# A change to a kernel

A Trainium2 kernel in Tile for eight cores. Each change is traced through the code before it is run; then its result is given, and at the end why.

## The inputs

From the reference program:

~~~python
kernel_name = 'mk_recurrent_d1_jaxref_r8_98e8c6'
~~~

The reference program's inputs, by name, type and shape, before any split over the cores:

~~~text
L0_attn_hidden_states: bfloat16 [8, 512, 128]
L0_attn_in_proj_w: bfloat16 [512, 128]
L0_attn_conv_w: bfloat16 [256, 32, 4]
L0_attn_conv_b: bfloat16 [256]
L0_attn_ln_g: bfloat16 [256]
L0_attn_ln_b: bfloat16 [256]
L0_attn_fc_w: bfloat16 [128, 256]
L0_attn_fc_b: bfloat16 [128]
L0_attn_cproj_w: bfloat16 [256, 128]
L0_attn_cproj_b: bfloat16 [256]
L0_attn_out_w: bfloat16 [128, 256]
L0_ffn_ln1_w: bfloat16 [128]
L0_ffn_ln1_b: bfloat16 [128]
L0_ffn_w_qkv: bfloat16 [128, 384]
L0_ffn_w_proj: bfloat16 [128, 128]
L0_ffn_ln2_w: bfloat16 [128]
L0_ffn_ln2_b: bfloat16 [128]
L0_ffn_gate_w: bfloat16 [128, 8]
L0_ffn_gate_b: bfloat16 [8]
L0_ffn_w1: bfloat16 [8, 128, 512]
L0_ffn_w2: bfloat16 [8, 512, 128]
~~~

## The kernel

This version passes the check below.

~~~python
import concourse.bass as bass
from concourse import mybir
F32 = mybir.dt.float32
BF = mybir.dt.bfloat16
I32 = mybir.dt.int32
AF = mybir.ActivationFunctionType
ALU = mybir.AluOpType
AX = mybir.AxisListType
ET = mybir.EngineType
EPS = 1e-5
SHIFT = 40.0
SCALE = 1.0 / (8.0 ** 0.5)
def input_shard_spec():
    return {"L0_attn_hidden_states": (("core_a", "core_b", "hbm"), None, None)}
def kernel(tc, ins, outs):
    nc = tc.nc
    out = outs[0]
    V, S, P, T = nc.vector, nc.scalar, nc.gpsimd, nc.tensor
    x_d = ins["L0_attn_hidden_states"]
    with tc.sbuf_pool(name="cst", bufs=1) as cst, tc.sbuf_pool(name="wk", bufs=2) as wk, \
         tc.sbuf_pool(name="pp", bufs=10) as pp, tc.psum_pool(name="ps", bufs=1) as ps:
        def sring(dt=F32):
            return ps.tile([128, 512], dt, name="sr", tag="sr", bufs=5)
        def misc(dt=F32):
            return ps.tile([128, 512], dt, name="ms", tag="ms", bufs=2)
        def cT(shape, dt, name):
            return cst.tile(shape, dt, name=name)
        region = tc.manual_schedule(engines={ET.PE, ET.Activation, ET.DVE, ET.Pool})
        region.__enter__()
        xt = cT([128, 4, 128], BF, "xt")
        nc.sync.dma_start(out=xt[:], in_=x_d[0].rearrange("(p t) d -> p t d", t=4))
        wqkv = cT([128, 384], BF, "wqkv")
        nc.scalar.dma_start(out=wqkv[:], in_=ins["L0_ffn_w_qkv"][:, :])
        rows1 = cT([2, 128], BF, "rows1")
        nc.sync.dma_start(out=rows1[0:1, :], in_=ins["L0_ffn_ln1_w"][:].unsqueeze(0))
        nc.sync.dma_start(out=rows1[1:2, :], in_=ins["L0_ffn_ln1_b"][:].unsqueeze(0))
        wprj_b = cT([128, 128], BF, "wprj_b")
        nc.sync.dma_start(out=wprj_b[:], in_=ins["L0_ffn_w_proj"][:, :])
        inw = cT([128, 4, 128], BF, "inw")
        nc.sync.dma_start(out=inw[:], in_=ins["L0_attn_in_proj_w"].rearrange("(c p) d -> p c d", p=128))
        rows = cT([11, 128], BF, "rows")
        for r, k in ((0, "L0_attn_ln_g"), (2, "L0_attn_ln_b"), (4, "L0_attn_conv_b"), (6, "L0_attn_cproj_b")):
            nc.sync.dma_start(out=rows[r:r + 2, :], in_=ins[k][:].rearrange("(c p) -> c p", c=2))
        nc.sync.dma_start(out=rows[8:9, :], in_=ins["L0_attn_fc_b"][:].unsqueeze(0))
        nc.sync.dma_start(out=rows[9:10, :], in_=ins["L0_ffn_ln2_w"][:].unsqueeze(0))
        nc.sync.dma_start(out=rows[10:11, :], in_=ins["L0_ffn_ln2_b"][:].unsqueeze(0))
        cvw = cT([128, 2, 32, 4], BF, "cvw")
        nc.sync.dma_start(out=cvw[:], in_=ins["L0_attn_conv_w"].rearrange("(c p) i k -> p c i k", p=128))
        gw_b = cT([128, 8], BF, "gw_b")
        nc.sync.dma_start(out=gw_b[:], in_=ins["L0_ffn_gate_w"][:, :])
        gb_b = cT([128, 8], BF, "gb_b")
        nc.sync.dma_start(out=gb_b[:], in_=ins["L0_ffn_gate_b"][:].partition_broadcast(128))
        l2w_b = cT([128, 128], BF, "l2w_b")
        nc.sync.dma_start(out=l2w_b[:], in_=ins["L0_ffn_ln2_w"][:].partition_broadcast(128))
        l2b_b = cT([128, 128], BF, "l2b_b")
        nc.sync.dma_start(out=l2b_b[:], in_=ins["L0_ffn_ln2_b"][:].partition_broadcast(128))
        fcw = cT([128, 256], BF, "fcw")
        nc.sync.dma_start(out=fcw[:], in_=ins["L0_attn_fc_w"][:, :])
        cpw = cT([128, 2, 128], BF, "cpw")
        nc.sync.dma_start(out=cpw[:], in_=ins["L0_attn_cproj_w"].rearrange("(c p) d -> p c d", p=128))
        ouw = cT([128, 256], BF, "ouw")
        nc.sync.dma_start(out=ouw[:], in_=ins["L0_attn_out_w"][:, :])
        w1 = cT([128, 8, 512], BF, "w1")
        nc.sync.dma_start(out=w1[:], in_=ins["L0_ffn_w1"].rearrange("e d h -> d e h"))
        w2 = cT([128, 4, 8, 128], BF, "w2")
        for i in range(4):
            nc.sync.dma_start(out=w2[:, i], in_=ins["L0_ffn_w2"][:, i * 128:(i + 1) * 128, :].rearrange("e p d -> p e d"))
        wz = cT([128, 512], BF, "wz")
        V.memset(wz[:], 0.0)
        sq0 = cT([128, 8], F32, "sq0")
        V.memset(sq0[:, 0:1], 1.0)
        S.activation(sq0[:, 1:2], sq0[:, 0:1], AF.Sqrt)
        pd = misc()
        for _ in range(13):
            T.matmul(pd[:], lhsT=wz[:, 0:128], rhs=wz[:], start=True, stop=True)
        io = cT([128, 128], I32, "io")
        P.iota(io[:], pattern=[[1, 128]], base=0, channel_multiplier=-1)
        pi = cT([128, 1], I32, "pi")
        P.iota(pi[:], pattern=[[1, 1]], base=0, channel_multiplier=1)
        rev = cT([128, 8], F32, "rev")
        P.iota(rev[:], pattern=[[-1, 8]], base=8, channel_multiplier=0, allow_small_or_imprecise_dtypes=True)
        vaug = cT([128, 4, 16, 32], F32, "vaug")
        P.memset(vaug[:], 1.0)
        cvA = cT([128, 2, 4, 128], BF, "cvA")
        idf = cT([128, 128], F32, "idf")
        V.tensor_scalar(idf[:], io[:], 0.0, None, op0=ALU.is_equal)
        idb = cT([128, 128], BF, "idb")
        V.tensor_copy(idb[:], idf[:])
        lq_i = cT([128, 1], I32, "lq_i")
        lk_i = cT([128, 1], I32, "lk_i")
        V.tensor_scalar(lq_i[:], pi[:], 3, 1, op0=ALU.logical_shift_right, op1=ALU.bitwise_and)
        V.tensor_scalar(lk_i[:], pi[:], 4, 1, op0=ALU.logical_shift_right, op1=ALU.bitwise_and)
        nlq = cT([128, 1], F32, "nlq")
        nlk = cT([128, 1], F32, "nlk")
        V.tensor_scalar(nlq[:], lq_i[:], -1.0, None, op0=ALU.mult)
        V.tensor_scalar(nlk[:], lk_i[:], -1.0, None, op0=ALU.mult)
        nsh = cT([128, 1], F32, "nsh")
        V.memset(nsh[:], -SHIFT)
        onb = cT([128, 128], BF, "onb")
        V.memset(onb[:], 1.0 / 256.0)
        on1 = cT([128, 128], BF, "on1")
        V.memset(on1[:], 1.0)
        st = cT([128, 4, 6], F32, "st")
        mv = cT([128, 4, 2], F32, "mv")
        for t in range(4):
            V.bn_stats(st[:, t], xt[:, t])
        for t in range(4):
            V.bn_aggr(mv[:, t], st[:, t])
        vv = cT([128, 2, 4], F32, "vv")
        V.tensor_scalar(vv[:, 0], mv[:, :, 1], 1.0 + EPS, EPS * EPS, op0=ALU.mult, op1=ALU.add)
        V.tensor_scalar(vv[:, 1], mv[:, :, 1], EPS, None, op0=ALU.add)
        sv = cT([128, 2, 4], F32, "sv")
        S.activation(sv[:], vv[:], AF.Sqrt)
        wqd = cT([128, 16, 4, 8], BF, "wqd")
        wkd = cT([128, 16, 4, 8], BF, "wkd")
        V.tensor_copy(wkd[:], wqkv[:, 128:256].rearrange("p (h i) -> p h i", i=8).unsqueeze(2).to_broadcast([128, 16, 4, 8]))
        rs = cT([128, 2, 4], F32, "rs")
        V.reciprocal(rs[:], sv[:])
        S.activation(sq0[:, 2:3], sq0[:, 0:1], AF.Exp)
        s1, r0 = rs[:, 0], rs[:, 1]
        xh = cT([128, 4, 128], F32, "xh")
        xn = cT([128, 4, 128], F32, "xn")
        xnb = cT([128, 4, 128], BF, "xnb")
        for t in range(4):
            V.tensor_scalar(xh[:, t], xt[:, t], mv[:, t, 0:1], s1[:, t:t + 1], op0=ALU.subtract, op1=ALU.mult)
        for t in range(4):
            P.tensor_scalar(xn[:, t], xt[:, t], mv[:, t, 0:1], r0[:, t:t + 1], op0=ALU.subtract, op1=ALU.mult)
        P.tensor_copy(xnb[:], xn[:])
        V.tensor_copy(wqd[:], wqkv[:, 0:128].rearrange("p (h i) -> p h i", i=8).unsqueeze(2).to_broadcast([128, 16, 4, 8]))
        pc = sring(BF)
        T.transpose(pc[:, 0:2], rows1[:], idb[0:2, 0:2])
        c1 = cT([128, 2], F32, "c1")
        V.tensor_copy(c1[:], pc[:, 0:2])
        t1f = cT([128, 512], F32, "t1f")
        t1h = cT([128, 512], BF, "t1h")
        t1l = cT([128, 512], BF, "t1l")
        for hf in range(2):
            pt = misc()
            for t in range(2):
                T.transpose(pt[:, t * 128:(t + 1) * 128], xh[:, 2 * hf + t], idf[:])
            hs_ = slice(256 * hf, 256 * hf + 256)
            S.activation(t1h[:, hs_], pt[:, 0:256], AF.Identity, bias=c1[:, 1:2], scale=c1[:, 0:1])
            V.tensor_scalar(t1f[:, hs_], pt[:, 0:256], c1[:, 0:1], c1[:, 1:2], op0=ALU.mult, op1=ALU.add)
            V.tensor_tensor(t1l[:, hs_], t1f[:, hs_], t1h[:, hs_], op=ALU.subtract)
        qT = cT([128, 4, 512], BF, "qT")
        kT = cT([128, 4, 512], BF, "kT")
        def qk_mm(g):
            r = []
            for w in (wkd, wqd):
                pq = sring() if g == 0 else misc()
                wg = w[:, 4 * g:4 * g + 4].rearrange("p h c i -> p (h c i)")
                T.matmul(pq[:], lhsT=wg, rhs=t1h[:], start=True, stop=False)
                T.matmul(pq[:], lhsT=wg, rhs=t1l[:], start=False, stop=True)
                r.append(pq)
            return r
        def qk_ev(g, r):
            for pq, dst, nl in ((r[0], kT, nlk), (r[1], qT, nlq)):
                hb = wk.tile([128, 512], BF, name="hb")
                S.activation(hb[:], pq[:], AF.Copy)
                V.scalar_tensor_tensor(dst[:, g], hb[:], nl[:], pq[:], op0=ALU.mult, op1=ALU.add)
        def s_quad(t, g):
            sp = [sring() for _ in range(4)]
            for kb in range(4):
                for j in range(4):
                    T.matmul(sp[j][:, kb * 128:(kb + 1) * 128],
                             lhsT=kT[32 * j:32 * j + 32, g, kb * 128:(kb + 1) * 128],
                             rhs=qT[32 * j:32 * j + 32, g, t * 128:(t + 1) * 128], start=True, stop=True)
            return sp
        def exps(sp):
            pe = []
            for j in range(4):
                p = pp.tile([128, 512], F32, name="pexp")
                S.activation(p[:], sp[j][:], AF.Exp, bias=nsh[:], scale=SCALE)
                pe.append(p)
            return pe
        def pvs(acc, g, pe):
            for kb in range(4):
                for j in range(4):
                    T.matmul(acc[32 * j:32 * j + 32, g], lhsT=vaug[:, kb, 4 * g + j, :],
                             rhs=pe[j][:, kb * 128:(kb + 1) * 128], start=kb == 0, stop=kb == 3,
                             tile_position=(0, 32 * j))
        gw = cT([128, 8], F32, "gw")
        gb = cT([128, 8], F32, "gb")
        wprj = cT([128, 128], F32, "wprj")
        l2w = cT([128, 128], F32, "l2w")
        l2b = cT([128, 128], F32, "l2b")
        cols = cT([128, 11], F32, "cols")
        sden = cT([128, 4, 16], F32, "sden")
        x1 = [cT([128, 128], F32, f"x1_{t}") for t in range(4)]
        oh = [cT([128, 8], F32, f"oh_{t}") for t in range(4)]
        xm = [cT([128, 8, 128], BF, f"xm_{t}") for t in range(4)]
        pre = [cT([128, 512], BF, f"pre_{t}") for t in range(4)]
        ost = cT([128, 4, 128], BF, "ost")
        sh = cT([128, 4, 128], F32, "sh")
        def newton1(var, nm, eps):
            v = wk.tile([128, 1], F32, name="nv" + nm)
            V.tensor_scalar(v[:], var, eps, None, op0=ALU.add)
            yi = wk.tile([128, 1], I32, name="ni" + nm)
            V.tensor_scalar(yi[:], v[:].bitcast(I32), 1, None, op0=ALU.logical_shift_right)
            y = wk.tile([128, 1], F32, name="ny" + nm)
            V.tensor_scalar(y[:].bitcast(I32), yi[:], -1.0, float(0x5F376908), op0=ALU.mult, op1=ALU.add)
            h = wk.tile([128, 1], F32, name="nh" + nm)
            V.tensor_scalar(h[:], v[:], -0.5, None, op0=ALU.mult)
            a = wk.tile([128, 1], F32, name="na" + nm)
            for c in (1.5008789, 1.5000006):
                V.scalar_tensor_tensor(a[:], y[:], h[:], y[:], op0=ALU.mult, op1=ALU.mult)
                V.scalar_tensor_tensor(y[:], a[:], c, y[:], op0=ALU.add, op1=ALU.mult)
            return y
        def chain(t, acc):
            yT = wk.tile([128, 4, 128], F32, name="yT")
            V.tensor_copy(yT[:], acc[:])
            yield
            py = misc()
            for g in range(4):
                T.transpose(py[:, g * 128:(g + 1) * 128], yT[:, g], idf[:])
            pyv = py[:].rearrange("p (h c) -> p h c", c=32)
            rc = wk.tile([128, 16], F32, name="rc")
            V.reciprocal(rc[:], pyv[:, :, 8])
            yn = wk.tile([128, 16, 8], F32, name="yn")
            V.tensor_tensor(yn[:], pyv[:, :, 0:8], rc[:].unsqueeze(2).to_broadcast([128, 16, 8]), op=ALU.mult)
            V.tensor_copy(sden[:, t], pyv[:, :, 8])
            yield
            pz = misc()
            T.transpose(pz[:, 0:128], yn[:].rearrange("p h i -> p (h i)"), idf[:])
            ynT = wk.tile([128, 128], F32, name="ynT")
            V.tensor_copy(ynT[:], pz[:, 0:128])
            yield
            po = misc()
            T.matmul(po[:, 0:128], lhsT=ynT[:], rhs=wprj[:], start=True, stop=True)
            V.tensor_tensor(x1[t][:], po[:, 0:128], xn[:, t], op=ALU.add)
            st2 = wk.tile([128, 6], F32, name="st2")
            V.bn_stats(st2[:], x1[t][:])
            mv2 = wk.tile([128, 2], F32, name="mv2")
            V.bn_aggr(mv2[:], st2[:])
            r2 = newton1(mv2[:, 1:2], "2", EPS)
            z = wk.tile([128, 128], F32, name="z")
            V.tensor_scalar(z[:], x1[t][:], mv2[:, 0:1], r2[:], op0=ALU.subtract, op1=ALU.mult)
            t2a = wk.tile([128, 128], F32, name="t2a")
            P.tensor_tensor(out=t2a[:], in0=z[:], in1=l2w[:], op=ALU.mult)
            t2b = wk.tile([128, 128], BF, name="t2b")
            P.tensor_tensor(out=t2b[:], in0=t2a[:], in1=l2b[:], op=ALU.add)
            yield
            yield
            pg = misc()
            T.transpose(pg[:, 0:128], z[:], idf[:])
            t2T = wk.tile([128, 128], F32, name="t2T")
            V.tensor_scalar(t2T[:], pg[:, 0:128], cols[:, 9:10], cols[:, 10:11], op0=ALU.mult, op1=ALU.add)
            yield
            pl = misc()
            T.matmul(pl[:, 0:8], lhsT=t2T[:], rhs=gw[:], start=True, stop=True)
            lg = wk.tile([128, 8], F32, name="lg")
            V.tensor_tensor(lg[:], pl[:, 0:8], gb[:], op=ALU.add)
            mx = wk.tile([128, 1], F32, name="mx")
            V.reduce_max(mx[:], lg[:], axis=AX.X)
            cand = wk.tile([128, 8], F32, name="cand")
            V.scalar_tensor_tensor(cand[:], lg[:], mx[:], rev[:], op0=ALU.is_equal, op1=ALU.mult)
            mx2 = wk.tile([128, 1], F32, name="mx2")
            V.reduce_max(mx2[:], cand[:], axis=AX.X)
            V.tensor_scalar(oh[t][:], cand[:], mx2[:], None, op0=ALU.is_equal)
            D = wk.tile([128, 8, 128], BF, name="D")
            for e in range(8):
                V.tensor_scalar(D[:, e], idb[:], oh[t][:, e:e + 1], None, op0=ALU.mult)
            yield
            yield
            for hf in range(2):
                px = misc()
                T.matmul(px[:], lhsT=t2b[:], rhs=D[:, 4 * hf:4 * hf + 4].rearrange("p e q -> p (e q)"), start=True, stop=True)
                if hf:
                    S.activation(xm[t][:, 4:8].rearrange("p e q -> p (e q)"), px[:], AF.Copy)
                else:
                    V.tensor_copy(xm[t][:, 0:4].rearrange("p e q -> p (e q)"), px[:])
                yield
        def moe_w1(t, fused):
            ph = misc()
            for i in range(4):
                for e in range(8):
                    T.matmul(ph[:, i * 128:(i + 1) * 128], lhsT=w1[:, e, i * 128:(i + 1) * 128], rhs=xm[t][:, e], start=e == 0, stop=e == 7)
                if i < 3:
                    yield
            if fused:
                S.activation(pre[t][:], ph[:], AF.Gelu_apprx_tanh)
            else:
                V.tensor_copy(pre[t][:], ph[:])
            yield
        def moe_gelu(t):
            S.activation(pre[t][:], pre[t][:], AF.Gelu_apprx_tanh)
        def moe_w2(t):
            sel = wk.tile([128, 8, 128], BF, name="sel")
            for hf in range(2):
                py = misc()
                for i in range(4):
                    T.matmul(py[:], lhsT=pre[t][:, i * 128:(i + 1) * 128], rhs=w2[:, i, 4 * hf:4 * hf + 4].rearrange("p e d -> p (e d)"), start=i == 0, stop=i == 3)
                if hf:
                    V.tensor_tensor(sel[:, 4:8], py[:].rearrange("p (e d) -> p e d", e=4),
                                    oh[t][:, 4:8].unsqueeze(2).to_broadcast([128, 4, 128]), op=ALU.mult)
                else:
                    for e in range(4):
                        S.activation(sel[:, e], py[:, e * 128:(e + 1) * 128], AF.Copy, scale=oh[t][:, e:e + 1])
                yield
            pf = misc()
            for e in range(8):
                T.matmul(pf[:, 0:128], lhsT=idb[:], rhs=sel[:, e], start=e == 0, stop=e == 7)
            f = wk.tile([128, 128], F32, name="f")
            V.tensor_tensor(f[:], pf[:, 0:128], x1[t][:], op=ALU.add)
            yield
            tf = wk.tile([128, 128], F32, name="tf")
            S.activation(tf[:], f[:], AF.Tanh, scale=0.5)
            fs = wk.tile([128, 128], F32, name="fs")
            P.tensor_tensor(out=fs[:], in0=f[:], in1=sh[:, t], op=ALU.mult)
            gg = wk.tile([128, 128], F32, name="gg")
            V.scalar_tensor_tensor(gg[:], tf[:], 1.0, fs[:], op0=ALU.add, op1=ALU.mult)
            V.tensor_tensor(ost[:, t], gg[:], xt[:, t], op=ALU.add)
            yield
        def sbranch():
            P.memset(cvA[:], 0.0)
            pT = misc(BF)
            T.transpose(pT[:, 0:11], rows[:], idb[0:11, 0:11])
            V.tensor_copy(cols[:], pT[:, 0:11])
            P.tensor_copy(wprj[:], wprj_b[:])
            P.tensor_copy(gw[:], gw_b[:])
            P.tensor_copy(gb[:], gb_b[:])
            P.tensor_copy(l2w[:], l2w_b[:])
            P.tensor_copy(l2b[:], l2b_b[:])
            yield
            pT = misc(BF)
            for c in range(4):
                T.transpose(pT[:, c * 128:(c + 1) * 128], inw[:, c], idb[:])
            inT = cT([128, 512], BF, "inT")
            V.tensor_copy(inT[:], pT[:])
            for c in range(2):
                for gg in range(4):
                    pr = slice(32 * gg, 32 * gg + 32)
                    P.tensor_copy(cvA[pr, c, :, 32 * gg:32 * gg + 32], cvw[pr, c].rearrange("p i k -> p k i"))
            yield
            pT = misc(BF)
            for t in range(4):
                T.transpose(pT[:, t * 128:(t + 1) * 128], xnb[:, t], idb[:])
            xnT = cT([128, 512], BF, "xnT")
            V.tensor_copy(xnT[:].rearrange("d (p t) -> d t p", t=4), pT[:].rearrange("d (t p) -> d t p", t=4))
            yield
            cvT = cT([128, 2, 4, 128], BF, "cvT")
            for c in range(2):
                pT = misc(BF)
                for k in range(4):
                    T.transpose(pT[:, k * 128:(k + 1) * 128], cvA[:, c, k], idb[:])
                V.tensor_copy(cvT[:, c].rearrange("p k o -> p (k o)"), pT[:])
                yield
            hT = cT([128, 2, 515], BF, "hT")
            P.memset(hT[:, :, 0:3], 0.0)
            g2 = cT([128, 2, 512], F32, "g2")
            for c in range(2):
                pm = misc()
                T.matmul(pm[:], lhsT=inT[:, c * 128:(c + 1) * 128], rhs=xnT[:], start=True, stop=True)
                V.tensor_copy(hT[:, c, 3:515], pm[:])
                yield
            for c in range(2):
                pm = misc()
                T.matmul(pm[:], lhsT=inT[:, 256 + c * 128:256 + (c + 1) * 128], rhs=xnT[:], start=True, stop=True)
                th = wk.tile([128, 512], F32, name="th")
                S.activation(th[:], pm[:], AF.Tanh, scale=0.5)
                V.scalar_tensor_tensor(g2[:, c], th[:], 1.0, pm[:], op0=ALU.add, op1=ALU.mult)
                yield
            pT = misc(BF)
            for c in range(2):
                T.transpose(pT[:, c * 128:(c + 1) * 128], fcw[:, c * 128:(c + 1) * 128], idb[:])
            for c in range(2):
                T.transpose(pT[:, 256 + c * 128:256 + (c + 1) * 128], ouw[:, c * 128:(c + 1) * 128], idb[:])
            fcT = cT([128, 4, 128], BF, "fcT")
            V.tensor_copy(fcT[:].rearrange("p c j -> p (c j)"), pT[:])
            ouT = fcT[:, 2:4]
            fcg = cT([128, 2, 128], BF, "fcg")
            for c in range(2):
                P.tensor_scalar(fcg[:, c], fcT[:, c], cols[:, c:c + 1], None, op0=ALU.mult)
            ouq = cT([128, 2, 128], BF, "ouq")
            P.tensor_scalar(ouq[:], ouT, 0.25, None, op0=ALU.mult)
            colb = cT([128, 2], BF, "colb")
            P.tensor_copy(colb[:], cols[:, 2:4])
            cpb2 = cT([128, 2], F32, "cpb2")
            P.tensor_scalar(cpb2[:], cols[:, 6:8], 2.0, None, op0=ALU.mult)
            yield
            h2 = cT([128, 2, 512], BF, "h2")
            hb2 = cT([128, 2, 512], BF, "hb2")
            for c in range(2):
                pm = misc()
                for k in range(4):
                    T.matmul(pm[:], lhsT=cvT[:, c, k], rhs=hT[:, c, k:k + 512], start=k == 0, stop=k == 3)
                V.scalar_tensor_tensor(h2[:, c], pm[:], cols[:, 4 + c:5 + c], g2[:, c], op0=ALU.add, op1=ALU.mult)
                P.tensor_scalar(hb2[:, c], h2[:, c], cpb2[:, c:c + 1], 1.0, op0=ALU.add, op1=ALU.mult)
                yield
            pm = misc()
            for c in range(2):
                T.matmul(pm[:, 0:128], lhsT=cpw[:, c], rhs=ouT[:, c], start=c == 0, stop=c == 1)
            for c in range(2):
                T.matmul(pm[:, 128:129], lhsT=fcT[:, c], rhs=colb[:, c:c + 1], start=c == 0, stop=c == 1)
            ocq = cT([128, 128], BF, "ocq")
            V.tensor_scalar(ocq[:], pm[:, 0:128], 0.25, None, op0=ALU.mult)
            fcb = cT([128, 1], F32, "fcb")
            V.tensor_tensor(fcb[:], pm[:, 128:129], cols[:, 8:9], op=ALU.add)
            fcbh = cT([128, 1], F32, "fcbh")
            V.tensor_scalar(fcbh[:], fcb[:], 0.5, None, op0=ALU.mult)
            yield
            pm = misc()
            for c in range(2):
                T.matmul(pm[:], lhsT=onb[:], rhs=h2[:, c], start=c == 0, stop=c == 1)
            hc = cT([128, 2, 512], BF, "hc")
            hs = cT([128, 2, 512], BF, "hs")
            for c in range(2):
                V.tensor_tensor(hc[:, c], h2[:, c], pm[:], op=ALU.subtract)
                P.tensor_tensor(out=hs[:, c], in0=hc[:, c], in1=hc[:, c], op=ALU.mult)
            yield
            yield
            yield
            pm = misc()
            for t in range(4):
                for c in range(2):
                    T.matmul(pm[:, t:t + 1], lhsT=hs[:, c, t * 128:(t + 1) * 128], rhs=onb[:, 0:1], start=c == 0, stop=c == 1)
            v = cT([128, 4], F32, "lv")
            V.tensor_scalar(v[:], pm[:, 0:4], 4 * EPS, None, op0=ALU.add)
            yi = cT([128, 4], I32, "li")
            V.tensor_scalar(yi[:], v[:].bitcast(I32), 1, None, op0=ALU.logical_shift_right)
            y = cT([128, 4], F32, "ly")
            V.tensor_scalar(y[:].bitcast(I32), yi[:], -1.0, float(0x5F376908), op0=ALU.mult, op1=ALU.add)
            a = cT([128, 4], F32, "la")
            for cc_ in (1.5008789, 1.5000006):
                V.tensor_tensor(a[:], y[:], y[:], op=ALU.mult)
                V.scalar_tensor_tensor(a[:], a[:], -0.5, v[:], op0=ALU.mult, op1=ALU.mult)
                V.scalar_tensor_tensor(y[:], a[:], cc_, y[:], op0=ALU.add, op1=ALU.mult)
            Dr = cT([128, 4, 128], BF, "Dr")
            for t in range(4):
                V.tensor_scalar(Dr[:, t], idb[:], y[:, t:t + 1], None, op0=ALU.mult)
            yield
            yield
            yield
            pm = misc()
            T.matmul(pm[:], lhsT=on1[:], rhs=Dr[:].rearrange("p t q -> p (t q)"), start=True, stop=True)
            rb = cT([128, 512], F32, "rb")
            S.activation(rb[:], pm[:], AF.Copy)
            yield
            pm = misc()
            for c in range(2):
                T.matmul(pm[:], lhsT=fcg[:, c], rhs=hc[:, c], start=c == 0, stop=c == 1)
            u = cT([128, 512], F32, "u")
            V.tensor_tensor(u[:], pm[:], rb[:], op=ALU.mult)
            th = wk.tile([128, 512], F32, name="th")
            S.activation(th[:], u[:], AF.Tanh, scale=0.5, bias=fcbh[:])
            ub = cT([128, 512], F32, "ub")
            P.tensor_scalar(ub[:], u[:], fcb[:], 1.0, op0=ALU.add, op1=ALU.mult)
            m2 = cT([128, 512], BF, "m2")
            V.scalar_tensor_tensor(m2[:], th[:], 1.0, ub[:], op0=ALU.add, op1=ALU.mult)
            yield
            yield
            yield
            pm = misc()
            tk = lambda a, t: a.rearrange("d (p t) -> d t p", t=4)[:, t]
            for t in range(4):
                tt = slice(t * 128, (t + 1) * 128)
                T.matmul(pm[:, tt], lhsT=tk(m2[:], t), rhs=ocq[:], start=True, stop=False)
                T.matmul(pm[:, tt], lhsT=tk(hb2[:, 0], t), rhs=ouq[:, 0], start=False, stop=False)
                T.matmul(pm[:, tt], lhsT=tk(hb2[:, 1], t), rhs=ouq[:, 1], start=False, stop=True)
            V.tensor_copy(sh[:].rearrange("p t d -> p (t d)"), pm[:])
            yield
        def step(g):
            return next(g, "end") != "end"
        fillers = []
        chains = []
        def pump():
            while chains:
                if step(chains[0]):
                    break
                chains.pop(0)
            while fillers:
                if step(fillers[0]):
                    break
                fillers.pop(0)
        r0_ = qk_mm(0)
        qk_ev(0, r0_)
        pv = misc()
        for t in range(4):
            T.matmul(pv[:, t * 128:(t + 1) * 128], lhsT=t1h[:, t * 128:(t + 1) * 128], rhs=wqkv[:, 256:384], start=True, stop=False)
            T.matmul(pv[:, t * 128:(t + 1) * 128], lhsT=t1l[:, t * 128:(t + 1) * 128], rhs=wqkv[:, 256:384], start=False, stop=True)
        sp = s_quad(0, 0)
        V.tensor_copy(vaug[:, :, :, 0:8], pv[:].rearrange("p (k h i) -> p k h i", k=4, i=8))
        qk_ev(1, qk_mm(1))
        fillers.append(sbranch())
        units = [(t, g) for t in range(4) for g in range(4)]
        acc = None
        for n, (t, g) in enumerate(units):
            if g == 0:
                acc = ps.tile([128, 4, 128], F32, name="acc", tag="acc", bufs=1)
            pe = exps(sp)
            if n + 1 < 16:
                sp = s_quad(*units[n + 1])
            if t == 0 and g < 2:
                qk_ev(g + 2, qk_mm(g + 2))
            if n > 1:
                pump()
            pvs(acc, g, pe)
            if n > 1:
                pump()
            if g == 3:
                chains.append(chain(t, acc))
                if t < 2:
                    fillers.append(moe_w1(t, False))
                if t < 3:
                    step(chains[0])
        def run(*gens):
            gens = list(gens)
            while gens:
                gens = [g for g in gens if step(g)]
        while fillers:
            pump()
        while len(chains) > 1:
            pump()
        def rest():
            yield from moe_w1(2, True)
            for t in range(2):
                moe_gelu(t)
            for t in range(3):
                yield from moe_w2(t)
        run(chains[0], rest())
        run(moe_w1(3, True))
        run(moe_w2(3))
        region.__exit__(None, None, None)
        every = cT([128, 8, 512], BF, "every")
        with tc.collective(replica_groups=[list(range(8))], shared_outs=[every[:]], sems=1) as cc:
            (recv,) = cc.sems
            cc.remote_dma_broadcast_einops(every[:], ost[:].rearrange("p t d -> p (t d)"), remote_sem=recv, repeat="R p f -> S p R f")
            cc.wait_inc(recv, 16, acquire=[every[:]])
        for b in range(8):
            (nc.sync if b % 2 else nc.scalar).dma_start(out=out[b].rearrange("(p t) d -> p t d", t=4), in_=every[:, b].rearrange("p (t d) -> p t d", t=4))
~~~

## The check

Each version is built for the chip and then run in the instruction-level simulator with its race detector on. The run must end, and the outputs must be finite and agree with the reference within bounds. A version can fail by a data race, a semaphore race, a deadlock, NaN or inf, wrong values, a read of memory that it has not written, or a refusal by the build. The simulator fills memory that was never written with NaN and refuses most reads of bytes that still belong to an earlier tile. Tile gives a tile its slot at its first write; tiles of one tag take their slots in the order in which the code first writes them, while other ready work may be reordered; a deadlock over slots is found when the kernel is built. The race detector takes semaphore waits and drains, with what follows from them, as order. Queue order serves between TensorE's matmuls and transposes, except in the row-tile case below; on another engine it does not order a compute instruction's write after an earlier compute instruction's read, whatever the distance. It also counts as data races, when nothing orders them, two engines on one PSUM bank and 32-partition quadrant, reads included; two matmuls from different row tiles of one tiling mode into one bank and quadrant; and two Pool instructions in which different Q7 cores both read or both write the same 16 partitions, the cores being counted from each operand's start partition. A wait on an engine's compute instruction covers its earlier compute instructions. Most reads of SBUF or PSUM bytes last written under another tensor's name are refused, padding included.

## Change 1, to the kernel above

~~~diff
--- before.py
+++ after.py
@@ -8,7 +8,7 @@
 AX = mybir.AxisListType
 ET = mybir.EngineType
 EPS = 1e-5
-SHIFT = 40.0
+SHIFT = 113.0
 SCALE = 1.0 / (8.0 ** 0.5)
 def input_shard_spec():
     return {"L0_attn_hidden_states": (("core_a", "core_b", "hbm"), None, None)}
@@ -70,7 +70,8 @@
         sq0 = cT([128, 8], F32, "sq0")
         V.memset(sq0[:, 0:1], 1.0)
         S.activation(sq0[:, 1:2], sq0[:, 0:1], AF.Sqrt)
-        pd = misc()
+        pd = sring()
+        pd2 = sring()
         for _ in range(13):
             T.matmul(pd[:], lhsT=wz[:, 0:128], rhs=wz[:], start=True, stop=True)
         io = cT([128, 128], I32, "io")
@@ -80,28 +81,34 @@
         rev = cT([128, 8], F32, "rev")
         P.iota(rev[:], pattern=[[-1, 8]], base=8, channel_multiplier=0, allow_small_or_imprecise_dtypes=True)
         vaug = cT([128, 4, 16, 32], F32, "vaug")
+        cvA = cT([128, 2, 4, 128], BF, "cvA")
         P.memset(vaug[:], 1.0)
-        cvA = cT([128, 2, 4, 128], BF, "cvA")
+        st = cT([128, 4, 6], F32, "st")
+        mv = cT([128, 4, 2], F32, "mv")
         idf = cT([128, 128], F32, "idf")
         V.tensor_scalar(idf[:], io[:], 0.0, None, op0=ALU.is_equal)
         idb = cT([128, 128], BF, "idb")
         V.tensor_copy(idb[:], idf[:])
-        lq_i = cT([128, 1], I32, "lq_i")
-        lk_i = cT([128, 1], I32, "lk_i")
-        V.tensor_scalar(lq_i[:], pi[:], 3, 1, op0=ALU.logical_shift_right, op1=ALU.bitwise_and)
-        V.tensor_scalar(lk_i[:], pi[:], 4, 1, op0=ALU.logical_shift_right, op1=ALU.bitwise_and)
+        ci = cT([128, 1], I32, "ci")
+        V.tensor_scalar(ci[:], pi[:], 3, 3, op0=ALU.logical_shift_right, op1=ALU.bitwise_and)
+        ri = cT([128, 1], I32, "ri")
+        V.tensor_scalar(ri[:], pi[:], 31, None, op0=ALU.bitwise_and)
+        e3 = cT([128, 1], F32, "e3")
+        V.tensor_scalar(e3[:], ci[:], 3.0, None, op0=ALU.is_equal)
         nlq = cT([128, 1], F32, "nlq")
         nlk = cT([128, 1], F32, "nlk")
-        V.tensor_scalar(nlq[:], lq_i[:], -1.0, None, op0=ALU.mult)
-        V.tensor_scalar(nlk[:], lk_i[:], -1.0, None, op0=ALU.mult)
-        nsh = cT([128, 1], F32, "nsh")
-        V.memset(nsh[:], -SHIFT)
-        onb = cT([128, 128], BF, "onb")
-        V.memset(onb[:], 1.0 / 256.0)
-        on1 = cT([128, 128], BF, "on1")
-        V.memset(on1[:], 1.0)
-        st = cT([128, 4, 6], F32, "st")
-        mv = cT([128, 4, 2], F32, "mv")
+        V.scalar_tensor_tensor(nlq[:], ci[:], 1.0, e3[:], op0=ALU.is_equal, op1=ALU.subtract)
+        V.scalar_tensor_tensor(nlk[:], ci[:], 2.0, e3[:], op0=ALU.is_equal, op1=ALU.subtract)
+        V.tensor_scalar(nlq[:], nlq[:], -1.0, None, op0=ALU.mult)
+        V.tensor_scalar(nlk[:], nlk[:], -1.0, None, op0=ALU.mult)
+        cbq = cT([128, 1], F32, "cbq")
+        cbk = cT([128, 1], F32, "cbk")
+        V.tensor_scalar(cbk[:], ri[:], 24.0, None, op0=ALU.is_equal)
+        V.tensor_scalar(cbq[:], cbk[:], -SHIFT, None, op0=ALU.mult)
+        wqd = cT([128, 16, 4, 8], BF, "wqd")
+        wkd = cT([128, 16, 4, 8], BF, "wkd")
+        P.memset(wqd[:, :, 3], 0.0)
+        P.memset(wkd[:, :, 3], 0.0)
         for t in range(4):
             V.bn_stats(st[:, t], xt[:, t])
         for t in range(4):
@@ -111,9 +118,7 @@
         V.tensor_scalar(vv[:, 1], mv[:, :, 1], EPS, None, op0=ALU.add)
         sv = cT([128, 2, 4], F32, "sv")
         S.activation(sv[:], vv[:], AF.Sqrt)
-        wqd = cT([128, 16, 4, 8], BF, "wqd")
-        wkd = cT([128, 16, 4, 8], BF, "wkd")
-        V.tensor_copy(wkd[:], wqkv[:, 128:256].rearrange("p (h i) -> p h i", i=8).unsqueeze(2).to_broadcast([128, 16, 4, 8]))
+        V.tensor_copy(wkd[:, :, 0:3], wqkv[:, 128:256].rearrange("p (h i) -> p h i", i=8).unsqueeze(2).to_broadcast([128, 16, 3, 8]))
         rs = cT([128, 2, 4], F32, "rs")
         V.reciprocal(rs[:], sv[:])
         S.activation(sq0[:, 2:3], sq0[:, 0:1], AF.Exp)
@@ -123,10 +128,6 @@
         xnb = cT([128, 4, 128], BF, "xnb")
         for t in range(4):
             V.tensor_scalar(xh[:, t], xt[:, t], mv[:, t, 0:1], s1[:, t:t + 1], op0=ALU.subtract, op1=ALU.mult)
-        for t in range(4):
-            P.tensor_scalar(xn[:, t], xt[:, t], mv[:, t, 0:1], r0[:, t:t + 1], op0=ALU.subtract, op1=ALU.mult)
-        P.tensor_copy(xnb[:], xn[:])
-        V.tensor_copy(wqd[:], wqkv[:, 0:128].rearrange("p (h i) -> p h i", i=8).unsqueeze(2).to_broadcast([128, 16, 4, 8]))
         pc = sring(BF)
         T.transpose(pc[:, 0:2], rows1[:], idb[0:2, 0:2])
         c1 = cT([128, 2], F32, "c1")
@@ -134,30 +135,41 @@
         t1f = cT([128, 512], F32, "t1f")
         t1h = cT([128, 512], BF, "t1h")
         t1l = cT([128, 512], BF, "t1l")
-        for hf in range(2):
-            pt = misc()
-            for t in range(2):
-                T.transpose(pt[:, t * 128:(t + 1) * 128], xh[:, 2 * hf + t], idf[:])
-            hs_ = slice(256 * hf, 256 * hf + 256)
-            S.activation(t1h[:, hs_], pt[:, 0:256], AF.Identity, bias=c1[:, 1:2], scale=c1[:, 0:1])
-            V.tensor_scalar(t1f[:, hs_], pt[:, 0:256], c1[:, 0:1], c1[:, 1:2], op0=ALU.mult, op1=ALU.add)
-            V.tensor_tensor(t1l[:, hs_], t1f[:, hs_], t1h[:, hs_], op=ALU.subtract)
+        h0, h1 = slice(0, 256), slice(256, 512)
+        pta, ptb = misc(), misc()
+        for t in range(4):
+            T.transpose((pta, ptb)[t // 2][:, (t % 2) * 128:(t % 2 + 1) * 128], xh[:, t], idf[:])
+        for _ in range(5):
+            T.matmul(pd2[:], lhsT=wz[:, 0:128], rhs=wz[:], start=True, stop=True)
+        S.activation(t1f[:, h0], pta[:, 0:256], AF.Identity, bias=c1[:, 1:2], scale=c1[:, 0:1])
+        V.tensor_scalar(t1f[:, h1], ptb[:, 0:256], c1[:, 0:1], c1[:, 1:2], op0=ALU.mult, op1=ALU.add)
+        V.tensor_copy(t1h[:, h0], t1f[:, h0])
+        V.tensor_copy(t1h[:, h1], t1f[:, h1])
+        P.tensor_tensor(out=t1l[:, h0], in0=t1f[:, h0], in1=t1h[:, h0], op=ALU.subtract)
+        V.tensor_tensor(t1l[:, h1], t1f[:, h1], t1h[:, h1], op=ALU.subtract)
+        V.tensor_copy(wqd[:, :, 0:3], wqkv[:, 0:128].rearrange("p (h i) -> p h i", i=8).unsqueeze(2).to_broadcast([128, 16, 3, 8]))
+        onb = cT([128, 128], BF, "onb")
+        V.memset(onb[:], 1.0 / 256.0)
+        on1 = cT([128, 128], BF, "on1")
+        V.memset(on1[:], 1.0)
+        for t in range(4):
+            P.tensor_scalar(xn[:, t], xt[:, t], mv[:, t, 0:1], r0[:, t:t + 1], op0=ALU.subtract, op1=ALU.mult)
+        P.tensor_copy(xnb[:], xn[:])
         qT = cT([128, 4, 512], BF, "qT")
         kT = cT([128, 4, 512], BF, "kT")
-        def qk_mm(g):
-            r = []
-            for w in (wkd, wqd):
-                pq = sring() if g == 0 else misc()
-                wg = w[:, 4 * g:4 * g + 4].rearrange("p h c i -> p (h c i)")
-                T.matmul(pq[:], lhsT=wg, rhs=t1h[:], start=True, stop=False)
-                T.matmul(pq[:], lhsT=wg, rhs=t1l[:], start=False, stop=True)
-                r.append(pq)
-            return r
-        def qk_ev(g, r):
-            for pq, dst, nl in ((r[0], kT, nlk), (r[1], qT, nlq)):
-                hb = wk.tile([128, 512], BF, name="hb")
-                S.activation(hb[:], pq[:], AF.Copy)
-                V.scalar_tensor_tensor(dst[:, g], hb[:], nl[:], pq[:], op0=ALU.mult, op1=ALU.add)
+        def qk_mm(g, which, alloc):
+            w = (wkd, wqd)[which]
+            pq = alloc()
+            wg = w[:, 4 * g:4 * g + 4].rearrange("p h c i -> p (h c i)")
+            T.matmul(pq[:], lhsT=wg, rhs=t1h[:], start=True, stop=False)
+            T.matmul(pq[:], lhsT=wg, rhs=t1l[:], start=False, stop=True)
+            return pq
+        def qk_hb(pq, which, sl=slice(0, 512)):
+            hb = wk.tile([128, 512], BF, name="hb", bufs=3)
+            S.activation(hb[:, sl], pq[:, sl], AF.Identity, bias=(cbk, cbq)[which][:])
+            return hb
+        def qk_st(g, pq, hb, which, sl=slice(0, 512)):
+            V.scalar_tensor_tensor((kT, qT)[which][:, g, sl], hb[:, sl], (nlk, nlq)[which][:], pq[:, sl], op0=ALU.mult, op1=ALU.add)
         def s_quad(t, g):
             sp = [sring() for _ in range(4)]
             for kb in range(4):
@@ -166,13 +178,10 @@
                              lhsT=kT[32 * j:32 * j + 32, g, kb * 128:(kb + 1) * 128],
                              rhs=qT[32 * j:32 * j + 32, g, t * 128:(t + 1) * 128], start=True, stop=True)
             return sp
-        def exps(sp):
-            pe = []
-            for j in range(4):
-                p = pp.tile([128, 512], F32, name="pexp")
-                S.activation(p[:], sp[j][:], AF.Exp, bias=nsh[:], scale=SCALE)
-                pe.append(p)
-            return pe
+        def exp1(spj):
+            p = pp.tile([128, 512], F32, name="pexp")
+            S.activation(p[:], spj[:], AF.Exp, scale=SCALE)
+            return p
         def pvs(acc, g, pe):
             for kb in range(4):
                 for j in range(4):
@@ -266,6 +275,7 @@
                 px = misc()
                 T.matmul(px[:], lhsT=t2b[:], rhs=D[:, 4 * hf:4 * hf + 4].rearrange("p e q -> p (e q)"), start=True, stop=True)
                 if hf:
+                    yield "a"
                     S.activation(xm[t][:, 4:8].rearrange("p e q -> p (e q)"), px[:], AF.Copy)
                 else:
                     V.tensor_copy(xm[t][:, 0:4].rearrange("p e q -> p (e q)"), px[:])
@@ -278,6 +288,7 @@
                 if i < 3:
                     yield
             if fused:
+                yield "a"
                 S.activation(pre[t][:], ph[:], AF.Gelu_apprx_tanh)
             else:
                 V.tensor_copy(pre[t][:], ph[:])
@@ -290,6 +301,7 @@
                 py = misc()
                 for i in range(4):
                     T.matmul(py[:], lhsT=pre[t][:, i * 128:(i + 1) * 128], rhs=w2[:, i, 4 * hf:4 * hf + 4].rearrange("p e d -> p (e d)"), start=i == 0, stop=i == 3)
+                yield "a"
                 if hf:
                     V.tensor_tensor(sel[:, 4:8], py[:].rearrange("p (e d) -> p e d", e=4),
                                     oh[t][:, 4:8].unsqueeze(2).to_broadcast([128, 4, 128]), op=ALU.mult)
@@ -357,6 +369,7 @@
                 pm = misc()
                 T.matmul(pm[:], lhsT=inT[:, 256 + c * 128:256 + (c + 1) * 128], rhs=xnT[:], start=True, stop=True)
                 th = wk.tile([128, 512], F32, name="th")
+                yield "a"
                 S.activation(th[:], pm[:], AF.Tanh, scale=0.5)
                 V.scalar_tensor_tensor(g2[:, c], th[:], 1.0, pm[:], op0=ALU.add, op1=ALU.mult)
                 yield
@@ -434,6 +447,7 @@
             pm = misc()
             T.matmul(pm[:], lhsT=on1[:], rhs=Dr[:].rearrange("p t q -> p (t q)"), start=True, stop=True)
             rb = cT([128, 512], F32, "rb")
+            yield "a"
             S.activation(rb[:], pm[:], AF.Copy)
             yield
             pm = misc()
@@ -442,6 +456,7 @@
             u = cT([128, 512], F32, "u")
             V.tensor_tensor(u[:], pm[:], rb[:], op=ALU.mult)
             th = wk.tile([128, 512], F32, name="th")
+            yield "a"
             S.activation(th[:], u[:], AF.Tanh, scale=0.5, bias=fcbh[:])
             ub = cT([128, 512], F32, "ub")
             P.tensor_scalar(ub[:], u[:], fcb[:], 1.0, op0=ALU.add, op1=ALU.mult)
@@ -459,59 +474,81 @@
                 T.matmul(pm[:, tt], lhsT=tk(hb2[:, 1], t), rhs=ouq[:, 1], start=False, stop=True)
             V.tensor_copy(sh[:].rearrange("p t d -> p (t d)"), pm[:])
             yield
-        def step(g):
-            return next(g, "end") != "end"
-        fillers = []
-        chains = []
-        def pump():
-            while chains:
-                if step(chains[0]):
-                    break
-                chains.pop(0)
-            while fillers:
-                if step(fillers[0]):
-                    break
-                fillers.pop(0)
-        r0_ = qk_mm(0)
-        qk_ev(0, r0_)
-        pv = misc()
+        class Bg:
+            def __init__(self, gen):
+                self.gen, self.tag = gen, None
+            def step(self):
+                self.tag = next(self.gen, "end")
+                return self.tag != "end"
+        def pump(q, slot):
+            while q:
+                if (q[0].tag == "a") != (slot == "a"):
+                    return
+                if q[0].step():
+                    return
+                q.pop(0)
+        fillers, chains = [], []
+        a128, arest = slice(0, 128), slice(128, 512)
+        k0 = qk_mm(0, 0, sring)
+        q0 = qk_mm(0, 1, sring)
+        k1 = qk_mm(1, 0, misc)
+        q1 = qk_mm(1, 1, misc)
+        hk0 = qk_hb(k0, 0)
+        qk_st(0, k0, hk0, 0)
+        hq0 = qk_hb(q0, 1, a128)
+        qk_st(0, q0, hq0, 1, a128)
+        hq0b = qk_hb(q0, 1, arest)
+        hk1 = qk_hb(k1, 0)
+        qk_st(1, k1, hk1, 0)
+        pv = sring()
         for t in range(4):
             T.matmul(pv[:, t * 128:(t + 1) * 128], lhsT=t1h[:, t * 128:(t + 1) * 128], rhs=wqkv[:, 256:384], start=True, stop=False)
             T.matmul(pv[:, t * 128:(t + 1) * 128], lhsT=t1l[:, t * 128:(t + 1) * 128], rhs=wqkv[:, 256:384], start=False, stop=True)
+        qk_st(0, q0, hq0b, 1, arest)
+        V.tensor_copy(vaug[:, :, :, 0:8], pv[:].rearrange("p (k h i) -> p k h i", k=4, i=8))
         sp = s_quad(0, 0)
-        V.tensor_copy(vaug[:, :, :, 0:8], pv[:].rearrange("p (k h i) -> p k h i", k=4, i=8))
-        qk_ev(1, qk_mm(1))
-        fillers.append(sbranch())
+        hq1 = qk_hb(q1, 1)
+        qk_st(1, q1, hq1, 1)
+        fillers.append(Bg(sbranch()))
         units = [(t, g) for t in range(4) for g in range(4)]
         acc = None
         for n, (t, g) in enumerate(units):
             if g == 0:
                 acc = ps.tile([128, 4, 128], F32, name="acc", tag="acc", bufs=1)
-            pe = exps(sp)
+            pe = [exp1(sp[0]), exp1(sp[1])]
+            if n in (1, 2):
+                for w in range(2):
+                    qk_st(g + 1, kq[w], qk_hb(kq[w], w), w)
+            pump(chains, "a")
+            pump(fillers, "a")
+            pe += [exp1(sp[2]), exp1(sp[3])]
             if n + 1 < 16:
                 sp = s_quad(*units[n + 1])
-            if t == 0 and g < 2:
-                qk_ev(g + 2, qk_mm(g + 2))
-            if n > 1:
-                pump()
             pvs(acc, g, pe)
-            if n > 1:
-                pump()
+            if n < 2:
+                kq = [qk_mm(g + 2, w, misc) for w in range(2)]
+            else:
+                for _ in range(2):
+                    pump(chains, "p")
+                    pump(fillers, "p")
             if g == 3:
-                chains.append(chain(t, acc))
+                chains.append(Bg(chain(t, acc)))
                 if t < 2:
-                    fillers.append(moe_w1(t, False))
+                    fillers.append(Bg(moe_w1(t, False)))
                 if t < 3:
-                    step(chains[0])
+                    chains[-1].step()
         def run(*gens):
-            gens = list(gens)
+            gens = [Bg(g) if not isinstance(g, Bg) else g for g in gens]
             while gens:
-                gens = [g for g in gens if step(g)]
-        while fillers:
-            pump()
+                gens = [g for g in gens if g.step()]
         while len(chains) > 1:
-            pump()
+            for k in "apap":
+                pump(chains, k)
+                pump(fillers, k)
         def rest():
+            for f in fillers:
+                while f.step():
+                    yield
             yield from moe_w1(2, True)
             for t in range(2):
                 moe_gelu(t)
~~~

### Trace

1. The diff, in order.
- `SHIFT` goes from 40.0 to 113.0.
- `pd` moves from tag `ms` to `sr`, and a dummy `pd2` is added on `sr`.
- Masks: `lq_i`, `lk_i` and `nsh` go. `ci`, `ri`, `e3`, `cbq`, `cbk` and new `nlq`/`nlk` come.
- `wqd`/`wkd`: block 3 is set to zero by Pool, blocks 0:3 copied by Vector.
- `xn`/`xnb`, `onb`/`on1`, `st`/`mv` move.
- `t1f`/`t1h`/`t1l` are split over three engines, with `pta` and `ptb` both on `ms`.
- `qk_mm`, `qk_hb`, `qk_st` replace the pair; `hb` gets bufs=3. `exp1` has no bias.
- `yield "a"` is put between some matmuls and their evacuations.
- `Bg` and `pump(q, slot)` replace the pumping; the start, main loop and tail are rewritten.

2. Does the softmax shift still come out right? Within 32 rows, `ci` is 0,1,2,3 for each 8 rows. `nlq` is (ci==1)-e3, negated: 0,-1,0,1. `nlk` is 0,0,-1,1. Then `dst = hb*nl + pq` gives q blocks hi, lo, hi and k blocks hi, hi, lo, so the dot product is hi·hi + lo·hi + hi·lo.
In block 3 `pq` is 0, because the weights are zero, so `hb` is only the bias. Row 24 (`ri`==24) holds 1 in k and -113 in q, both exact in bf16; rows 25–31 hold zero. The exponent gets -113/8**0.5 = -39.95, against -40 before, and the ratio is unaffected by the shift. The lo·lo term is lost: about 2^-18 of a product, the size of the rounding of lo already present. No visible value fault.

3. Who writes the new names first? `pi` precedes `ci` and `ri`; `ci` precedes `e3` and the `scalar_tensor_tensor`s. All are [128,1] on Vector, integer in and F32 out, with small exact values. `cbk` and `cbq` precede `qk_hb`. Pool memsets write `wqd[:, :, 3]` and Vector writes `0:3`, so all 32 columns are written before `qk_mm`. `onb`, `on1`, `xnb` still precede `sbranch`. Pool's new `t1l` subtraction has only SBUF operands. The Trainium skill's PSUM page bars Pool from PSUM; `pta` is read by ScalarE and `ptb` by Vector, so that rule is kept.

4. Slots of `sr` (5 banks), by first write: `pd` 0, `pc` 1, `pd2` 2 (written after `pc`), `k0` 3, `q0` 4. `pv` takes `pd`'s bank. `s_quad(0,0)` needs four more: `pc`, `pd2`, `k0`, `q0`. The last readers are `c1`, none, `qk_st(0, k0, ...)`, and `qk_st(0, q0, hq0b, 1, arest)`. All stand before `sp = s_quad(0, 0)`. Unit 1's quad takes `pv` and three old score tiles, and all four `exp1` calls precede it. No cycle.
`pd2` has no reader; could a row-tiled score matmul race with it? The scores wait for `kT`, made from `k0`, whose matmuls follow `pd2` on TensorE. That wait covers `pd2`.

5. `ms` (2 banks) at the start: `pta`, `ptb`, then `k1`, `q1` after both evacuations, which are issued earlier. At n=0 `kq` for group 2 takes both banks after `qk_st(1, q1, ...)`. At n=1 these are consumed with g+1=2 before `s_quad` of unit 2, then group 3 is made. At n=2 it is consumed with g+1=3 before unit 3. Fillers first run at n=2's "p" pumps, with both banks released.

6. `hb`: hk0, hq0, hq0b take slots 0–2, hk1 slot 0 after `qk_st(0, k0, ...)`, hq1 slot 1 after the a128 `qk_st`. hq0 and hq0b are partly written, but each is read only on its own slice. `hq0b` on ScalarE and the a128 `qk_st` on Vector both read `q0`'s bank with no data edge: a collision? Accesses of one PSUM tile by two engines are serialised as a bank pair; the old code's two independent reads of `pt` by ScalarE and Vector had the same shape and depended on that tracking.

7. Can held tiles exhaust `ms` under the new yields? Every generator holds at most one: `px`, `ph`, `py` or `pm`. Only `chains[0]` and `fillers[0]` advance; the extra `chains[-1].step()` only copies `acc` to `yT`. Two tiles for two banks. The free bank serves the other queue even while `ph` is held over four yields.

8. Running the filler by hand. `sbranch` steps 1,2 at n=2; 3,4 at n=3; 5,6 at n=4; 7 and 8 ("a") at n=5; 9 and 10 ("a") at n=6; 11,12,13 at n=7; 14–21 through n=11; 22 ("a") at n=12; 23, 24 ("a") at n=13; 25–27 at n=14; 28 (`sh`) then the end at n=15, where `moe_w1(0)` starts.
Chain 0 starts at n=3, steps 2–9 in n=4..7, 10 ("a") at n=8, 11 at n=9. Thus `xm[0]` is full well before `moe_w1(0)`. `wprj` and `cols` come from step 1 at n=2, before the chain's step 4.

9. Later chains. Chain 1 copies `acc` at n=7, before unit 8 rewrites that single bank; it takes steps 2,3 at n=9, reaches 10 at n=13, and at n=14 `xm[1]` is full. Chain 2 copies at n=11, takes 2,3 at n=14 and 4,5 at n=15. Two `yT` slots suffice, since chain 0's was read at n=4.

10. The tail. With "apap", chain 2 goes 6,7; 8,9; then 10, 11, end, and chain 3 takes step 1 in the same pump. Meanwhile `moe_w1(0)` ends and `moe_w1(1)` reaches step 3. `rest()` first drains `fillers`, so `pre[1]` is written before `moe_gelu(1)`. `xm[2]` was full at chain 2's step 11, before `moe_w1(2, True)`. `run` accepts a `Bg` and ignores the tags, so no "a" is stranded. `sh` is written before `moe_w2`.
The loop cannot spin either: each round offers both slot kinds.

11. Remaining places. Pool's partial `cvA` copies still follow its memset through the tile's dependency, and steps 1 and 2 stay adjacent. `th` and `rb` get slots at their first write, after the yield. `hb` grows by 1 KiB; SBUF growth is small.

12. Forecast: no fault found. The riskiest access is the unordered-looking pair of reads of `q0`'s bank by ScalarE and Vector, closed by the same-bank serialisation within one tile. Next is the bank budget of `ms` across the new yields, closed by one live tile per generator. A small remainder of risk lies in the dropped lo·lo term near an expert tie.

Verdict before the run: it passes the check (chance of passing: 84 in 100).

### Result

The version passed the check.

## Why change 1 passed

A near version deadlocked:

~~~text
concourse.bass_interp.DeadlockException: Deadlock detected!
Tile acc_882 (needed by I-911, InstMatmult from kernel.py::188) is waiting for a slot of tag 'acc' (without tag= or offset=, a tile's tag is its name) of pool 'ps' (bufs=1); all of that tag's slots are held by acc_588.
If the tiles on a line above must be live at the same time, raise bufs= for their tag or give some of them another tag.
Core 0, ins I-912, InstMatmult from kernel.py::188 deadlocked waiting for instruction I-911, InstMatmult from kernel.py::188 to start in instruction I-912
[cut]
~~~

From that version to this one:

~~~diff
--- before.py
+++ after.py
@@ -536,6 +536,6 @@
                 if t < 2:
                     fillers.append(Bg(moe_w1(t, False)))
-                if len(chains) == 1 and t < 3:
-                    chains[0].step()
+                if t < 3:
+                    chains[-1].step()
         def run(*gens):
             gens = [Bg(g) if not isinstance(g, Bg) else g for g in gens]
~~~

The easiest place to break is the single-slot accumulator: `acc = ps.tile(..., tag="acc", bufs=1)`. Chain 1 is appended at n=7, when chain 0 has taken only steps 1–9 of its eleven yields. At n=8 `pvs` first writes the next accumulator, before that unit's "p" pumps. The old accumulator's last reader, `V.tensor_copy(yT[:], acc[:])`, must therefore stand in the code before that write, or at least ahead of the Vector work that waits for matmuls behind that write on TensorE. `chains[-1].step()` under `if t < 3` puts it there, at the end of n=7, whatever stands ahead in the queue.

In the near version `len(chains) == 1` was false at n=7, so the copy waited until chain 0 was popped, at n=9. By then the matmuls of n=8 already stood ahead of it in the code. On Vector the copy stood behind `sbranch`'s PSUM reads of n=8, such as `V.scalar_tensor_tensor(h2[:, c], ...)`, whose own matmuls stood behind those of `pvs` on TensorE. The message fits: `acc_882` "is waiting for a slot of tag 'acc'", held by `acc_588`. These are likely the accumulators of t=2 and t=1; the message gives no unit numbers. The rule comes from the code's `bufs=1` and the message: a tag's slot is freed only after its earlier tile's last access. Chain 0 passed there because it was alone in the list. Chain 2 at n=11 would have met the same fault (not run).

On a chip. No chip run of this version is shown, and a pass in the simulator leaves that open.

The trace in hindsight. Step 9 decided it, with step 7: the copy stands at n=7, "before unit 8 rewrites that single bank". Its recount holds: chain 1 takes steps 2,3 at n=9, and chain 2 takes 2,3 at n=14.

Step 3, "integer in and F32 out", is false as said of "All": `ci` and `ri` are I32 outputs, and the later operations also read F32. Step 7's "`ph` is held over four yields" is exact only for the fused `moe_w1`, in `rest()` and in `run(moe_w1(3, True))`; the queued `moe_w1(t, False)` holds it over three. Neither affects the verdict.

The run settles for the simulator the doubts of steps 2 and 6, on the dropped lo·lo term and the bank of `q0`.

To carry over. When generators are queued around a one-slot PSUM tag, check that each tile's last reader is emitted before the next tile's first write, even when an older generator still stands ahead in the queue.
